# A change to a kernel

A Trainium2 kernel in raw Bass for eight cores. Each change is traced through the code before it is run; then its result is given, and at the end why.

## The inputs

From the reference program:

~~~python
kernel_name = 'mk_macaron_d1_jaxref_1024_b04e4e'
def setup_inputs(seed: int = 0):
    np.random.seed(seed)
    _w = jnp.asarray
    def _L0_attn_setup():
        import jax, jax.numpy as jnp
        import numpy as np
        B, S, D = (2, 2048, 1024)
        H = 16
        K = 21
        HD = D // H
        def _tisa_bias(amplitudes, sharpness, offsets, seq_len):
            rel = jnp.arange(-(seq_len - 1), seq_len, dtype=jnp.float32)
            d = rel[None, None, :] - offsets[:, :, None]
            scores = amplitudes[:, :, None] * jnp.exp(-jnp.abs(sharpness)[:, :, None] * d * d)
            scores = scores.sum(axis=1)
            idx = jnp.arange(seq_len)
            rel_idx = idx[None, :] - idx[:, None] + (seq_len - 1)
            return scores[:, rel_idx]
        key = jax.random.key(seed)
        ks = jax.random.split(key, 7)
        x = jax.random.normal(ks[0], (B, S, D), dtype=jnp.float32)
        w_in = jax.random.normal(ks[1], (D, 3 * D), dtype=jnp.float32) * (1.0 / np.sqrt(D))
        w_gate = jax.random.normal(ks[2], (D, 2 * D), dtype=jnp.float32) * (1.0 / np.sqrt(D))
        b_gate = jnp.zeros((2 * D,), dtype=jnp.float32)
        amplitudes = jax.random.normal(ks[3], (H, K), dtype=jnp.float32) * 0.1
        sharpness = jax.random.uniform(ks[4], (H, K), dtype=jnp.float32, minval=0.05, maxval=0.3)
        max_fv, min_fv = (S // 2, 5)
        offsets = jax.random.uniform(ks[5], (H, K), dtype=jnp.float32, minval=-float(max_fv), maxval=float(max_fv))
        return {'x': x, 'w_in': w_in, 'w_gate': w_gate, 'b_gate': b_gate, 'amplitudes': amplitudes, 'sharpness': sharpness, 'offsets': offsets}
    _L0_attn_in = _L0_attn_setup()
    def _L0_ffn_setup():
        import jax, jax.numpy as jnp
        import numpy as np
        HIDDEN = 1024
        N_ROUTED = 16
        N_SHARED = 2
        TOP_K = 2
        MID_R = HIDDEN // 4
        MID_S = HIDDEN // 2
        key = jax.random.key(seed)
        ks = jax.random.split(key, 8)
        s = 0.02
        return {'x': jax.random.normal(ks[0], (2, 1024, HIDDEN), dtype=jnp.float32), 'router_w': jax.random.normal(ks[1], (HIDDEN, N_ROUTED), dtype=jnp.float32) * s, 'wg_r': jax.random.normal(ks[2], (N_ROUTED, HIDDEN, MID_R), dtype=jnp.float32) * s, 'wu_r': jax.random.normal(ks[3], (N_ROUTED, HIDDEN, MID_R), dtype=jnp.float32) * s, 'wd_r': jax.random.normal(ks[4], (N_ROUTED, MID_R, HIDDEN), dtype=jnp.float32) * s, 'wg_s': jax.random.normal(ks[5], (N_SHARED, HIDDEN, MID_S), dtype=jnp.float32) * s, 'wu_s': jax.random.normal(ks[6], (N_SHARED, HIDDEN, MID_S), dtype=jnp.float32) * s, 'wd_s': jax.random.normal(ks[7], (N_SHARED, MID_S, HIDDEN), dtype=jnp.float32) * s}
    _L0_ffn_in = _L0_ffn_setup()
    _d = {
        "L0_attn_x": _L0_attn_in["x"],
        "L0_attn_w_in": _L0_attn_in["w_in"],
        "L0_attn_w_gate": _L0_attn_in["w_gate"],
        "L0_attn_b_gate": _L0_attn_in["b_gate"],
        "L0_attn_amplitudes": _L0_attn_in["amplitudes"],
        "L0_attn_sharpness": _L0_attn_in["sharpness"],
        "L0_attn_offsets": _L0_attn_in["offsets"],
        "L0_ffn_router_w": _L0_ffn_in["router_w"],
        "L0_ffn_wg_r": _L0_ffn_in["wg_r"],
        "L0_ffn_wu_r": _L0_ffn_in["wu_r"],
        "L0_ffn_wd_r": _L0_ffn_in["wd_r"],
        "L0_ffn_wg_s": _L0_ffn_in["wg_s"],
        "L0_ffn_wu_s": _L0_ffn_in["wu_s"],
        "L0_ffn_wd_s": _L0_ffn_in["wd_s"],
    }
    _x0 = _d["L0_attn_x"]
    _d["L0_attn_x"] = jax.random.normal(jax.random.fold_in(jax.random.key(seed), 1), (8, 2048, 1024), dtype=_x0.dtype)
    del _x0
    return _d
~~~

## The kernel

This version passes the check below. Parts that the changes do not touch are left out, as marked.

~~~python
from contextlib import ExitStack
import numpy as np
import ml_dtypes
import concourse.bass as bass
import concourse.mybir as mybir
from concourse.bass_utils import run_bass_kernel_spmd
F32 = mybir.dt.float32
BF16 = mybir.dt.bfloat16
F16 = mybir.dt.float16
AF = mybir.ActivationFunctionType
ALU = mybir.AluOpType
AXX = mybir.AxisListType.X
S, DM, H, HD = 2048, 1024, 16, 64
NT, NDCH = S // 128, DM // 128
NE, NSH, MIDR, MIDS = 16, 2, 256, 512
TB, NTB = 512, S // 512
NU = NE + 2 * NSH
TAB = 2 * S - 1
NGRP = 8
NBLK = 47
NRING = 3
NXR = 5
EW = 4096
RP = 2048
# ... lines 25 to 34 left out
ENGS = ("tensor", "vector", "scalar", "sync", "gpsimd")
class Ph:
# ... lines 37 to 39 left out
    def wait(self, eng, ev):
        if ev is not None:
            self.items[eng].append(("w", ev))
    def waits(self, eng, evs):
        for ev in evs:
            self.wait(eng, ev)
    def op(self, eng, fn, inc=None, amt=1):
        ev = None
# ... lines 48 to 52 left out
    def dma(self, eng, out, in_, inc, slow=False):
        return self.op(eng, lambda h, o=out, i=in_, s=slow: h.dma_start(
            out=o, in_=i, allow_slow_non_contiguous=s), inc=inc, amt=16)
    def drain(self, eng):
        self.items[eng].append(("o", lambda h: h.drain(), None, 1))
    def emit(self):
        with self.nc.Block() as block:
            for eng in ENGS:
# ... lines 61 to 63 left out
                def run(h, items=items):
                    waited = {}
                    pending = {}
                    def flush():
                        for sname in sorted(pending):
                            v = pending[sname]
                            if waited.get(sname, -1) < v:
# ... lines 71 to 99 left out
def _ap(t, off, dims):
    return bass.AP(t, int(off), [[int(a), int(b)] for a, b in dims])
def build_nc():
# ... lines 103 to 113 left out
    identb_d = nc.dram_tensor("identb", [128, 128], BF16, kind="ExternalInput")
    idf32_d = nc.dram_tensor("idf32", [128, 128], F32, kind="ExternalInput")
    onesf_d = nc.dram_tensor("onesf", [128, 128], F32, kind="ExternalInput")
# ... lines 117 to 119 left out
    out_d = nc.dram_tensor("out", [S, DM], F32, kind="ExternalOutput")
# ... lines 121 to 125 left out
    h_d = nc.dram_tensor("h_scr", [S, DM], BF16)
# ... lines 127 to 132 left out
    names += [f"dh{i}" for i in range(7)]
    names += [f"{k}{i}" for k in ("drl", "dxx", "do") for i in range(4)]
    names += [f"dp{i}_{j}" for i in range(NRING) for j in range(2)]
# ... lines 136 to 141 left out
    with ExitStack() as octx:
        sems = {n: octx.enter_context(nc.semaphore(n)) for n in cnt}
        def SB(ctx, name, shape, dt):
            return ctx.enter_context(nc.sbuf_tensor(name, shape, dt))
# ... lines 146 to 158 stand in the diff
            return ("v", cnt["v"])
        def sev():
            return ("s", cnt["s"])
        def blanket(ph):
            for e in ENGS:
# ... lines 164 to 166 left out
        def ffn_phase(tag):
            with ExitStack() as ctx:
                ph = Ph(nc, sems, cnt)
                blanket(ph)
                first = tag == 0
# ... lines 172 to 181 stand in the diff
                hst = [htb[:, i * DM: i * DM + DM] for i in range(4)]
                hst += [xrb[:, i * DM: i * DM + DM] for i in range(3)]
                xr = [xrb[:, i * DM: i * DM + DM] for i in range(NXR)]
                xTb = sb("xT", 2 * DM, BF16)
                cmp = xTb
                xT = [xTb[:, i * DM: i * DM + DM] for i in range(2)]
                htf = htb[:, :].bitcast(F32)
                yst = [htf[:, i * DM: i * DM + DM] for i in range(2)]
                gs = sb("gs", 2 * TB, BF16)
# ... lines 191 to 194 left out
                hT = blk[:, 4 * MIDR: 6 * MIDR]
                cf = sb("cf", CFN, F32)
                cb = sb("cb", 256, BF16)
                stats = sb("st", NT * 12, F32)
                mv = sb("mv", NT * 2, F32)
# ... lines 200 to 206 stand in the diff
                wk = sb("wk", 256, F32)
                mb = sb("mb", 256, BF16)
                scA = blkf[:, 0:384]
                scB = blkf[:, 384:768]
# ... lines 211 to 224 left out
                pX = PS(ctx, f"f{tag}_pX", [128, DM], BF16)
                pG = PS(ctx, f"f{tag}_pG", [128, 512], F32)
                pY = PS(ctx, f"f{tag}_pY", [128, DM], F32)
                pS = [PS(ctx, f"f{tag}_pS{i}", [128, DM], F32) for i in range(2)]
                pH = pG[:, 0:128].bitcast(BF16)
                def V(fn, *evs):
                    for e in evs:
                        ph.wait("vector", e)
                    return ph.op("vector", fn, inc="v")
                def A(fn, *evs):
                    for e in evs:
                        ph.wait("scalar", e)
                    return ph.op("scalar", fn, inc="s")
                def T(fn, last=True):
                    return ph.op("tensor", fn, inc="t" if last else None)
                x_in_ev = [None] * 4
                ev_tab_out = None
                st_done = {}
                def group_stats(q4):
                    for t in range(q4 * 4, q4 * 4 + 4):
                        for hh in range(2):
                            ev = V(lambda h, t=t, hh=hh: h.bn_stats(
                                out=stats[:, t * 12 + hh * 6: t * 12 + hh * 6 + 6],
                                in_=xt[:, t * DM + hh * 512: t * DM + hh * 512 + 512]),
                                x_in_ev[q4])
                    return ev
                ev_tab_mm = None
                if first:
# ... lines 253 to 308 left out
                    for ch in range(4):
# ... lines 310 to 312 left out
                        for jg in range(3):
                            q = slot[4 + nq % 2]
                            ev = A(lambda h, q=q, ch=ch, jg=jg, n=n: h.activation(
                                out=q[:, 0:n], in_=slot[ch][:, 0:n], func=AF.Square,
                                bias=cpr[:, 6 + jg: 7 + jg]),
                                ev_rel[ch], ev_cp, ev_q[nq % 2])
                            ev = A(lambda h, q=q, jg=jg, n=n: h.activation(
                                out=q[:, 0:n], in_=q[:, 0:n], func=AF.Exp,
                                scale=cpr[:, 3 + jg: 4 + jg]), ev)
# ... lines 322 to 325 left out
                            else:
                                ev_a = V(lambda h, q=q, ac=ac, jg=jg, n=n:
# ... lines 328 to 330 left out
                                    op0=ALU.mult, op1=ALU.add), ev, ev_a)
# ... lines 332 to 337 left out
                        for i in range(2):
                            m = min(512, n - 512 * i)
                            ph.wait("tensor", ev_pe[i])
                            ev = T(lambda h, i=i, m=m, ac=ac: h.matmul(
                                pS[i][0:16, 0:m], reduc, ac[:, 512 * i: 512 * i + m],
                                start=True, stop=True))
                            t_exp.append((ch, i, m, ev))
                        ev_ac[ch % 2] = ev_tab_mm = ev
                        if ch % 2:
                            st_done[ch // 2] = group_stats(ch // 2)
                    for args in t_exp:
                        table_exp(*args)
                    ph.waits("sync", ev_pe)
                    ev_tab_out = ph.dma("sync", etab_d[:, :], etab16[0:16, 0:TAB], "det")
                ev_cf = [ph.dma("sync", cf[:, :], cf_d[:, :], "dx"),
                         ph.dma("sync", cb[:, :], cb_d[:, :], "dx")]
                if first:
                    src_s, src_r, qw = ws_pk, wr_pk, "gpsimd"
# ... lines 356 to 361 stand in the diff
                    return (ph.dma(qw, wsg[:, :], src_s[n, :, 0: 2 * NDCH * MIDS],
                                   f"dsg{tag}"),
                            ph.dma(qw, wsd[:, :], src_s[n, :, 2 * NDCH * MIDS: WSC],
                                   f"dsd{tag}"))
                ws_ev = {0: load_shared(0, [x_in_ev[1]])}
                ph.wait(qw, ev_tab_mm)
                ev_pre = []
                for i in range(NRING):
                    for k in range(3):
                        ev = ph.dma(qw, ring[k][:, i * RP: (i + 1) * RP],
# ... lines 372 to 448 stand in the diff
                        gus = [("gu", n, tb, mc) for mc in range(4)]
                        units += gus[:1]
                        if (n, tb) != (0, 0):
                            pn, pt_ = (n, tb - 1) if tb else (n - 1, NTB - 1)
# ... lines 453 to 463 left out
                x_ev = [None] * NT
                def next_address():
                    if addr_q:
                        ph.op("tensor", addr_q.pop(0))
                def unit_parts():
                    i = uat[0]
                    uat[0] += 1
                    kind, n, tb, k = units[i]
                    sl = i % 2
                    ps = pS[sl]
                    pb = (n * NTB + tb) % 2
                    if kind == "gu":
                        def part0():
                            ph.wait("tensor", s_free[sl])
                            ph.wait("tensor", ws_ev[n][0])
                            for c in range(NDCH):
# ... lines 480 to 486 stand in the diff
                            p_ev[("g", i)] = A(lambda h: h.activation(
                                out=gs[:, sl * TB: sl * TB + TB],
                                in_=ps[:, 0:512], func=AF.Silu), ev, gs_free[sl])
                        def part1():
                            for c in range(NDCH):
# ... lines 492 to 498 stand in the diff
                            gu_last[n] = p_ev[("u", i)] = ev
                        def fin():
                            ev = p_ev[("u", i)]
                            ev = V(lambda h: h.tensor_tensor(
                                out=pbuf[:, (pb * 4 + k) * TB: (pb * 4 + k) * TB + TB],
                                in0=ps[:, 512:1024], in1=gs[:, sl * TB: sl * TB + TB],
                                op=ALU.mult), ev, p_ev[("g", i)],
                                dd_ev.get((n * NTB + tb - 2, 3), ev_tab_out))
                            s_free[sl] = gs_free[sl] = ev
                            p_ev[(n, tb, k)] = ev
                            if (n, tb, k) == (0, NTB - 1, 3):
                                ph.wait(qw, gu_last[0])
                                ws_ev[1] = [ph.dma(
                                    qw, wsg[:, :], src_s[1, :, 0: 2 * NDCH * MIDS],
                                    f"dsg{tag}")]
                    else:
                        tile = tb * 4 + k
                        def half(hv):
                            if hv == 0:
                                ph.wait("tensor", s_free[sl])
                                ph.wait("tensor", ws_ev[n][1])
                                ph.wait("tensor", p_ev[(n, tb, 3)])
                            for mc in range(4):
                                ev = T(lambda h, mc=mc: h.matmul(
                                    ps[:, hv * 512: hv * 512 + 512],
                                    pbuf[:, (pb * 4 + mc) * TB + k * 128:
                                         (pb * 4 + mc) * TB + k * 128 + 128],
# ... lines 526 to 533 left out
                        def fin():
                            ev = dd_ev[(n * NTB + tb, k)]
                            s_free[sl] = V(lambda h: h.scalar_tensor_tensor(
                                out=xt[:, tile * DM: tile * DM + DM], in0=ps[:, :],
                                scalar=0.5, in1=xt[:, tile * DM: tile * DM + DM],
                                op0=ALU.mult, op1=ALU.add), ev, x_ev[tile])
                            x_ev[tile] = s_free[sl]
                            if (n, tb, k) == (0, NTB - 1, 3):
                                ph.wait(qw, ev)
                                ws_ev[1].append(ph.dma(
# ... lines 544 to 546 left out
                def unit():
                    a0, a1, a2, _ = unit_parts()
                    a0()
                    a1()
                    a2()
                ahead = []
                def unit_begin():
                    a0, a1, a2, _ = unit_parts()
                    a0()
                    a1()
                    ahead.append(a2)
                def unit_end():
                    ahead.pop(0)()
                def bc(t, off, dims):
                    return _ap(t, off, [(t.shape[1], 128)] + dims)
# ... lines 562 to 568 stand in the diff
                        out=sm[:, col * 16: col * 16 + 16],
                        in_=bc(src, 0, TE), axis=AXX), ev)
                    ev = V(lambda h: h.tensor_tensor(
                        out=bc(wk, 0, TE), in0=bc(src, 0, TE),
                        in1=bc(sm, col * 16, per_t), op=ALU.is_equal), ev)
                    ev = V(lambda h: h.tensor_tensor(
                        out=bc(wk, 0, TE), in0=bc(wk, 0, TE),
                        in1=bc(cf, CF_REV, per_e), op=ALU.mult), ev, *ev_cf)
# ... lines 577 to 583 left out
                ev_o1 = top(lg, oh1, 0, ev)
                ev = V(lambda h: h.scalar_tensor_tensor(
                    out=lg2[:, :], in0=oh1[:, :], scalar=-1e30, in1=lg[:, :],
                    op0=ALU.mult, op1=ALU.add), ev_o1)
                ev_o2 = top(lg2, oh2, 1, ev)
                ev_mb = V(lambda h: h.tensor_tensor(
                    out=mb[:, :], in0=oh1[:, :], in1=oh2[:, :], op=ALU.add), ev_o2)
# ... lines 591 to 595 left out
                ph.wait("tensor", ev_hf)
# ... lines 597 to 790 left out
                def gather(b):
                    ph.wait("gpsimd", ev_idx)
                    ph.wait("gpsimd", tr_ev.get(b - NXR))
# ... lines 794 to 798 left out
                def transp(b):
                    ph.wait("tensor", xg_ev[b])
                    ph.wait("tensor", xT_ev.get(b - 1, ev_hf))
# ... lines 802 to 839 left out
                def block_g(b):
# ... lines 841 to 843 left out
                    ph.waits("tensor", st_ev.get(b - 2, []))
                    ph.wait("tensor", hc_ev.get(b - 1, ev_pgfree[0]))
# ... lines 846 to 870 left out
                def block_d(b):
                    k = b % 2
                    ph.wait("tensor", hc_ev[b])
                    ph.wait("tensor", yc_ev.get(b - 1, ev_sl))
                    for hv in range(2):
                        for m in range(2):
                            ev = T(lambda h, hv=hv, m=m: h.matmul(
# ... lines 878 to 881 left out
                                last=(m == 1 and hv == 1))
# ... lines 883 to 900 left out
                for b in range(NBLK):
# ... lines 902 to 908 left out
                    while uat[0] < len(units) and budget >= ucost[units[uat[0]][0]] / 2:
                        budget -= ucost[units[uat[0]][0]]
                        a0, a1, a2, _ = unit_parts()
# ... lines 912 to 933 left out
                def cgather(j):
                    t, k = j // 2, j % 2
                    ph.wait("gpsimd", cd_ev.get(j - 8))
# ... lines 937 to 953 left out
                for u in range(rest):
                    unit()
                    goal = max(0, (u - 1) * 24 // rest) if u + 1 < rest else 32
                    while done < goal:
# ... lines 958 to 961 left out
                if not first:
                    for t in range(NT):
                        ph.wait("sync", x_ev[t])
                        if t % 4 == 3:
                            ev = ph.dma(
                                "sync",
                                _ap(out_d, (t - 3) * 128 * DM,
                                    [(DM, 128), (128 * DM, 4), (1, DM)]),
                                _ap(xt, (t - 3) * DM,
                                    [(NT * DM, 128), (DM, 4), (1, DM)]), f"do{t // 4}")
                            out_ev.append(ev)
                    ph.waits("sync", out_ev)
                    ph.op("sync", lambda h: h.nop())
                ph.emit()
        def attn_phase():
            with ExitStack() as ctx:
                ph = Ph(nc, sems, cnt)
                blanket(ph)
# ... lines 980 to 985 stand in the diff
                ebuf = sb("e", 2 * EW, F16)
                wpart = [sb(f"w{k}", NDCH * 128, BF16) for k in range(3)]
                pexp = sb("pexp", 2 * 1024, BF16)
                pt = sb("pt", 4 * 1024, BF16)
                num_sb = sb("num", 512, F32)
# ... lines 991 to 1000 left out
                stats = sb("st", NT * 12, F32)
                mv = sb("mv", NT * 2, F32)
                vtmp = sb("vt_", NT, F32)
                rstd = sb("rs", NT, F32)
                negmr = sb("nm", NT, F32)
                htb = [pt[:, i * DM: i * DM + DM] for i in range(4)]
                p_s = PS(ctx, "at_ps", [128, 2 * 1024], F32)
                p_n = PS(ctx, "at_pn", [128, 512], F32)
                p_d = PS(ctx, "at_pd", [128, 512], F32)
                p_f = PS(ctx, "at_pf", [128, 2 * 512], F32)
                def V(fn, *evs):
                    ph.waits("vector", evs)
                    return ph.op("vector", fn, inc="v")
                def A(fn, *evs):
                    ph.waits("scalar", evs)
                    return ph.op("scalar", fn, inc="s")
                def G(fn, *evs):
                    ph.waits("gpsimd", evs)
                    return ph.op("gpsimd", fn, inc="g")
                def T(fn, last=True):
                    return ph.op("tensor", fn, inc="t" if last else None)
                def D(eng, out, in_, inc, *evs):
                    ph.waits(eng, evs)
# ... lines 1024 to 1058 left out
                ln_free = [None] * 4
                tr_ev = {}
                hf_ev = {}
                for q4 in range(4):
                    ts = range(q4 * 4, q4 * 4 + 4)
# ... lines 1064 to 1068 left out
                    for t in ts:
                        ev_mv = V(lambda h, t=t: h.bn_aggr(
                            out=mv[:, t * 2: t * 2 + 2],
                            in_=stats[:, t * 12: t * 12 + 12]), ev)
                    c4 = slice(q4 * 4, q4 * 4 + 4)
# ... lines 1074 to 1079 left out
                    ev_rs = A(lambda h, c4=c4: h.activation(
                        out=rstd[:, c4], in_=vtmp[:, c4], func=AF.Sqrt), ev)
                    ev_nm = V(lambda h, q4=q4, c4=c4: h.scalar_tensor_tensor(
# ... lines 1083 to 1086 left out
                    for t in ts:
                        ev_ap = A(lambda h, t=t: h.activation(
                            out=htb[t % 4], in_=xt[:, t * DM: t * DM + DM],
                            func=AF.Identity, bias=negmr[:, t: t + 1],
                            scale=rstd[:, t: t + 1]), ev_nm, ev_rs, tr_ev.get(t - 4))
                        ph.wait("tensor", ev_ap)
                        ph.wait("tensor", ln_free[t % 4])
                        pl = p_s[:, (t % 4) * 512: (t % 4) * 512 + 512].bitcast(BF16)
# ... lines 1095 to 1121 left out
                def project(g, part, tch):
                    st = {}
                    def piece(i):
                        if i == 0:
# ... lines 1126 to 1129 left out
                            for t in range(4):
                                ph.wait("tensor", hf_ev[tch * 4 + t])
                        b = st["b"]
                        if part < 2:
                            for c in (2 * i, 2 * i + 1):
                                ev = T(lambda h, c=c: h.matmul(
# ... lines 1136 to 1139 left out
                                    last=c == NDCH - 1)
                        else:
                            t = tch * 4 + i
                            for c in range(NDCH):
                                ev = T(lambda h, c=c: h.matmul(
# ... lines 1145 to 1148 left out
                                    last=c == NDCH - 1)
# ... lines 1150 to 1153 left out
                    def evac():
# ... lines 1155 to 1176 left out
                        if tch == 3 and part < 2:
# ... lines 1178 to 1180 left out
                            ph.wait("sync", sc_last.get(g - 2))
# ... lines 1182 to 1199 left out
                def norms(g):
# ... lines 1201 to 1256 left out
                    def evac3():
# ... lines 1258 to 1260 left out
                        last = [ev, None]
# ... lines 1262 to 1306 left out
                NS = NGRP * 64
                exp_ev = {}
                mul_ev = {}
                blk_ev = {}
                copy_ev = [None, None]
# ... lines 1312 to 1317 left out
                def scores(s):
                    g, qg, c2, hd = step_of(s)
                    o = kqv(g)
                    base, mb = hd * 64, 64 - hd * 64
                    ph.wait("tensor", exp_ev.get(s - 2))
# ... lines 1323 to 1328 left out
                    if s < 2:
                        for t in range(4):
                            ph.wait("tensor", ln_free[t])
# ... lines 1332 to 1348 left out
                def multiply(s):
                    g, qg, c2, hd = step_of(s)
# ... lines 1351 to 1362 left out
                def pv_num(k):
# ... lines 1364 to 1366 left out
                    if c2 == 0:
                        ph.wait("tensor", copy_ev[0])
                        ph.wait("tensor", v_ev[g])
                    for j in range(2):
                        for hd in range(2):
                            vo = (g % 2) * S + (2 * c2 + j) * 128 + hd * 64
                            po = ((2 * k + hd) % 4) * 1024 + j * 512
                            ev = T(lambda h, hd=hd, vo=vo, po=po, j=j: h.matmul(
# ... lines 1375 to 1377 left out
                                last=(j == 1 and hd == 1))
                    return ev
                def pv_den(k):
                    g, qg, c2, _ = step_of(2 * k)
                    if c2 == 0:
                        ph.wait("tensor", copy_ev[1])
                        if k == 0:
                            ph.wait("tensor", ev_on)
                    for j in range(2):
                        for hd in range(2):
                            po = ((2 * k + hd) % 4) * 1024 + j * 512
                            r = 32 * (2 * j + hd)
                            ev = T(lambda h, po=po, r=r: h.matmul(
                                p_d[r: r + 32, :], on32[:, :], pt[:, po: po + 512],
                                start=(c2 == 0), stop=(c2 == 7)),
                                last=(j == 1 and hd == 1))
                    blk_ev[k] = ev
                    pv_last[g] = ev
                def finish(k, s):
# ... lines 1397 to 1432 left out
                    def scale():
# ... lines 1434 to 1443 left out
                while s < NS + 6 + 15:
# ... lines 1445 to 1458 left out
                    if s >= 4 and k < NS // 2:
                        first = k % 8 == 0
# ... lines 1461 to 1488 left out
                    if s == NS - 64:
                        wg_ev = []
                        for c in range(NDCH):
                            wg_ev.append(D(
                                "gpsimd", hf[:, c * S: c * S + S],
                                w_gate[c * 128: c * 128 + 128, :], "dwg",
                                *[w_used[p] for p in range(3)]))
                        bias = kq[:, 0: 2 * 2 * DM].bitcast(F32)
                        ev_bias = D("sync", bias[:, :],
                                    _ap(b_gate, 0, [(0, 128), (1, 2 * DM)]), "dx",
                                    sc_last[NGRP - 2])
                    s += 1
                while pieces:
# ... lines 1502 to 1505 left out
                g_free = [exp_ev[NS - 2], exp_ev[NS - 1], f_free[0]]
                ph.wait("tensor", f_free[1])
                for e in wg_ev:
                    ph.wait("tensor", e)
                ph.wait("vector", sc_last[NGRP - 1])
                ph.wait("vector", ev_bias)
# ... lines 1512 to 1517 stand in the diff
                        p2 = it % 2
                        ph.wait("tensor", g_free[it % 3])
                        if hv == 0 and t % 4 == 3:
                            for g in range(NGRP):
                                ph.wait("tensor", af_ev[(g, 3 - t // 4)])
                        for part in (1, 0):
                            for c in range(NDCH):
                                ev = T(lambda h, c=c, part=part, t=t, hv=hv,
                                       pb=pb: h.matmul(
                                    pb[:, part * 512: part * 512 + 512],
                                    af[:, c * S + t * 128: c * S + t * 128 + 128],
                                    hf[:, c * S + part * DM + hv * 512:
                                       c * S + part * DM + hv * 512 + 512],
                                    start=(c == 0), stop=(c == NDCH - 1)),
                                    last=c == NDCH - 1)
# ... lines 1533 to 1535 left out
                        a2 = gt[:, p2 * 1024: p2 * 1024 + 512]
                        s2 = sg[:, p2 * 512: p2 * 512 + 512]
                        ev_g = V(lambda h, pb=pb, hv=hv, g2=g2: h.tensor_tensor(
                            out=g2, in0=pb[:, 512:1024],
                            in1=bias[:, DM + hv * 512: DM + hv * 512 + 512],
                            op=ALU.add), ev_g, sg_ev[p2])
                        sg_ev[p2] = A(lambda h, s2=s2, g2=g2: h.activation(
                            out=s2, in_=g2, func=AF.Sigmoid), ev_g, am_ev.get(it - 2),
                            mul_ev[NS - 1])
                        ev_a = V(lambda h, pb=pb, hv=hv, a2=a2: h.tensor_tensor(
                            out=a2, in0=pb[:, 0:512],
                            in1=bias[:, hv * 512: hv * 512 + 512], op=ALU.add), ev,
                            am_ev.get(it - 2))
                        g_free[it % 3] = ev_a
# ... lines 1550 to 1559 stand in the diff
        attn_phase()
        ffn_phase(1)
    return nc
_CACHE = {}
def _consts():
    if "c" not in _CACHE:
        rel = (np.arange(TAB, dtype=np.float32) - (S - 1))
        ind2 = np.zeros((128, 2), dtype=ml_dtypes.bfloat16)
# ... lines 1568 to 1581 left out
        cf[:, CF_K3:CF_K3 + 5] = NRING * np.arange(1, 6)
# ... lines 1583 to 1642 left out
~~~

## The check

Each version is built for the chip and then run in the instruction-level simulator with its race detector on. The run must end, and the outputs must be finite and agree with the reference within bounds. A version can fail by a data race, a semaphore race, a deadlock, NaN or inf, wrong values, a read of memory that it has not written, or a refusal by the build. The simulator fills memory that was never written with NaN and refuses most reads of bytes that still belong to an earlier tile.

## Change 1, to the kernel above

~~~diff
--- before.py
+++ after.py
@@ -146,13 +146,14 @@
         def PS(ctx, name, shape, dt):
             return ctx.enter_context(nc.psum_tensor(name, shape, dt))
         xt = SB(octx, "xt", [128, NT * DM], F32)
-        hf = SB(octx, "hf", [128, NDCH * S], BF16)
         identb = SB(octx, "identb_s", [128, 128], BF16)
-        idf32 = SB(octx, "idf32_s", [128, 128], F32)
-        onesf = SB(octx, "onesf_s", [128, 128], F32)
+        idones = SB(octx, "idones_s", [128, 256], F32)
+        idf32 = idones[:, 0:128]
+        onesf = idones[:, 128:256]
         sel = SB(octx, "sel_s", [128, 2], F32)
         ind2 = SB(octx, "ind2_s", [128, 2], BF16)
         rw_im = SB(octx, "rw_im", [128, NDCH * NE], BF16)
+        late = {}
         def tev():
             return ("t", cnt["t"])
         def vev():
@@ -172,10 +173,18 @@
                 AX = [(1, 128)]
                 def sb(name, cols, dt):
                     return SB(ctx, f"f{tag}_{name}", [128, cols], dt)
-                ring = [sb(f"ring{k}", NRING * RP, BF16) for k in range(3)]
+                ro = NRING * RP
+                if first:
+                    hx = hf = sb("hf", NDCH * S, BF16)
+                    ring = [sb("ring0", ro, BF16), sb("ring1", ro, BF16)]
+                    pbuf = sb("p", 2 * 4 * TB, BF16)
+                else:
+                    ring = [sb("ring0", ro, BF16), sb("ring1", ro, BF16)]
+                    pbuf = sb("p", NDCH * S - 2 * ro, BF16)
+                    hx = sb("hT", NDCH * S, BF16)
+                ring.append(sb("ring2", ro, BF16))
                 wsg = sb("wsg", 2 * NDCH * MIDS, BF16)
                 wsd = sb("wsd", 4 * DM, BF16)
-                pbuf = sb("p", 2 * 4 * TB, BF16)
                 xrb = sb("xr", NXR * DM, BF16)
                 htb = sb("ht", 4 * DM, BF16)
                 rhsb = xrb
@@ -200,7 +209,7 @@
                 vtmp = sb("vt", NT, F32)
                 rstd = sb("rs", NT, F32)
                 negmr = sb("nm", NT, F32)
-                lg = sb("lg", 256, F32)
+                lg = sb("lg", 256, F32) if first else idones
                 lg2 = sb("lg2", 256, F32)
                 oh1 = sb("oh1", 256, F32)
                 oh2 = sb("oh2", 256, F32)
@@ -356,6 +365,8 @@
                 else:
                     src_s, src_r, qw = wsb_d, wrb_d, "sync"
                     ph.wait(qw, ("dcv", cnt["dcv"]))
+                    for e in ENGS:
+                        ph.waits(e, late["hd"])
                 def load_shared(n, evs):
                     for e in evs:
                         ph.wait(qw, e)
@@ -372,77 +383,83 @@
                                     src_r[i, :, k * RP: (k + 1) * RP],
                                     f"dp{i}_{tag}")
                     ev_pre.append(ev)
-                pL = [pX, pY[:, 0:512].bitcast(BF16)]
-                ln_free = [None, None]
-                hd_ev = []
-                ht_tr = []
-                hf_ev = []
-                def logits(t):
-                    ph.wait("tensor", hf_ev[t])
-                    for c in range(NDCH):
-                        ev = T(lambda h, t=t, c=c: h.matmul(
-                            pG[:, t * 16: t * 16 + 16],
-                            hf[:, c * S + t * 128: c * S + t * 128 + 128],
-                            rw_im[:, c * 16: c * 16 + 16],
-                            start=(c == 0), stop=(c == NDCH - 1)),
-                            last=(c == NDCH - 1 and t == NT - 1))
-                    return ev
-                def group_scale(q4):
-                    ev = st_done[q4] if q4 in st_done else group_stats(q4)
-                    for t in range(q4 * 4, q4 * 4 + 4):
-                        ev_mv = V(lambda h, t=t: h.bn_aggr(
-                            out=mv[:, t * 2: t * 2 + 2],
-                            in_=stats[:, t * 12: t * 12 + 12]), ev)
-                    c4 = slice(q4 * 4, q4 * 4 + 4)
-                    ev = V(lambda h, q4=q4, c4=c4: h.tensor_scalar(
-                        out=vtmp[:, c4],
-                        in0=_ap(mv, q4 * 8 + 1, [(NT * 2, 128), (2, 4)]),
-                        scalar1=1e-5, scalar2=None, op0=ALU.add), ev_mv)
-                    ev = V(lambda h, c4=c4: h.reciprocal(
-                        out=vtmp[:, c4], in_=vtmp[:, c4]), ev)
-                    ev_rs = A(lambda h, c4=c4: h.activation(
-                        out=rstd[:, c4], in_=vtmp[:, c4], func=AF.Sqrt), ev)
-                    ev_nm = V(lambda h, q4=q4, c4=c4: h.scalar_tensor_tensor(
-                        out=negmr[:, c4],
-                        in0=_ap(mv, q4 * 8, [(NT * 2, 128), (2, 4)]),
-                        scalar=-1.0, in1=rstd[:, c4],
-                        op0=ALU.mult, op1=ALU.mult), ev_rs)
-                    return ev_nm, ev_rs
-                nx = group_scale(0)
-                for q4 in range(4):
-                    ts = range(q4 * 4, q4 * 4 + 4)
-                    ev_nm, ev_rs = nx
-                    if q4 < 3:
-                        nx = group_scale(q4 + 1)
-                    for t in ts:
-                        sl = t % 7
-                        if t >= 7:
-                            ph.wait("scalar", ht_tr[t - 7])
-                            ph.wait("scalar", hd_ev[t - 7])
-                        ev_ap = A(lambda h, t=t, sl=sl: h.activation(
-                            out=hst[sl], in_=xt[:, t * DM: t * DM + DM],
-                            func=AF.Identity, bias=negmr[:, t: t + 1],
-                            scale=rstd[:, t: t + 1]), ev_nm, ev_rs)
-                        ph.wait("sync", ev_ap)
-                        hd_ev.append(ph.dma("sync", h_d[t * 128: t * 128 + 128, :],
-                                            hst[sl], f"dh{sl}"))
-                        ph.wait("tensor", ev_ap)
-                        ph.wait("tensor", ln_free[t % 2])
+                def norm_phase():
+                    pL = [pX, pY[:, 0:512].bitcast(BF16)]
+                    ln_free = [None, None]
+                    hd_ev = []
+                    ht_tr = []
+                    hf_ev = []
+                    def logits(t):
+                        ph.wait("tensor", hf_ev[t])
                         for c in range(NDCH):
-                            ev = T(lambda h, sl=sl, c=c, t=t: h.transpose(
-                                pL[t % 2][:, c * 128: c * 128 + 128],
-                                hst[sl][:, c * 128: c * 128 + 128],
-                                identb[:, :]), last=c == NDCH - 1)
-                        ht_tr.append(ev)
-                        ev_hf = V(lambda h, t=t: h.tensor_copy(
-                            out=_ap(hf, t * 128,
-                                    [(NDCH * S, 128), (S, NDCH), (1, 128)]),
-                            in_=pL[t % 2][:, 0:DM]), ev)
-                        ln_free[t % 2] = ev_hf
-                        hf_ev.append(ev_hf)
-                        if t:
-                            logits(t - 1)
-                ev_lg = logits(NT - 1)
+                            ev = T(lambda h, t=t, c=c: h.matmul(
+                                pG[:, t * 16: t * 16 + 16],
+                                hf[:, c * S + t * 128: c * S + t * 128 + 128],
+                                rw_im[:, c * 16: c * 16 + 16],
+                                start=(c == 0), stop=(c == NDCH - 1)),
+                                last=(c == NDCH - 1 and t == NT - 1))
+                        return ev
+                    def group_scale(q4):
+                        ev = st_done[q4] if q4 in st_done else group_stats(q4)
+                        for t in range(q4 * 4, q4 * 4 + 4):
+                            ev_mv = V(lambda h, t=t: h.bn_aggr(
+                                out=mv[:, t * 2: t * 2 + 2],
+                                in_=stats[:, t * 12: t * 12 + 12]), ev)
+                        c4 = slice(q4 * 4, q4 * 4 + 4)
+                        ev = V(lambda h, q4=q4, c4=c4: h.tensor_scalar(
+                            out=vtmp[:, c4],
+                            in0=_ap(mv, q4 * 8 + 1, [(NT * 2, 128), (2, 4)]),
+                            scalar1=1e-5, scalar2=None, op0=ALU.add), ev_mv)
+                        ev = V(lambda h, c4=c4: h.reciprocal(
+                            out=vtmp[:, c4], in_=vtmp[:, c4]), ev)
+                        ev_rs = A(lambda h, c4=c4: h.activation(
+                            out=rstd[:, c4], in_=vtmp[:, c4], func=AF.Sqrt), ev)
+                        ev_nm = V(lambda h, q4=q4, c4=c4: h.scalar_tensor_tensor(
+                            out=negmr[:, c4],
+                            in0=_ap(mv, q4 * 8, [(NT * 2, 128), (2, 4)]),
+                            scalar=-1.0, in1=rstd[:, c4],
+                            op0=ALU.mult, op1=ALU.mult), ev_rs)
+                        return ev_nm, ev_rs
+                    nx = group_scale(0)
+                    for q4 in range(4):
+                        ts = range(q4 * 4, q4 * 4 + 4)
+                        ev_nm, ev_rs = nx
+                        if q4 < 3:
+                            nx = group_scale(q4 + 1)
+                        for t in ts:
+                            sl = t % 7
+                            if t >= 7:
+                                ph.wait("scalar", ht_tr[t - 7])
+                                ph.wait("scalar", hd_ev[t - 7])
+                            ev_ap = A(lambda h, t=t, sl=sl: h.activation(
+                                out=hst[sl], in_=xt[:, t * DM: t * DM + DM],
+                                func=AF.Identity, bias=negmr[:, t: t + 1],
+                                scale=rstd[:, t: t + 1]), ev_nm, ev_rs)
+                            ph.wait("sync", ev_ap)
+                            hd_ev.append(ph.dma("sync", h_d[t * 128: t * 128 + 128, :],
+                                                hst[sl], f"dh{sl}"))
+                            ph.wait("tensor", ev_ap)
+                            ph.wait("tensor", ln_free[t % 2])
+                            for c in range(NDCH):
+                                ev = T(lambda h, sl=sl, c=c, t=t: h.transpose(
+                                    pL[t % 2][:, c * 128: c * 128 + 128],
+                                    hst[sl][:, c * 128: c * 128 + 128],
+                                    identb[:, :]), last=c == NDCH - 1)
+                            ht_tr.append(ev)
+                            ev_hf = V(lambda h, t=t: h.tensor_copy(
+                                out=_ap(hf, t * 128,
+                                        [(NDCH * S, 128), (S, NDCH), (1, 128)]),
+                                in_=pL[t % 2][:, 0:DM]), ev)
+                            ln_free[t % 2] = ev_hf
+                            hf_ev.append(ev_hf)
+                            if t:
+                                logits(t - 1)
+                    ev_lg = logits(NT - 1)
+                    return hd_ev, ev_hf, ev_lg
+                if first:
+                    hd_ev, ev_hf, ev_lg = norm_phase()
+                else:
+                    hd_ev, ev_hf, ev_lg = late["hd"], None, None
                 units = []
                 for n in range(NSH):
                     for tb in range(NTB):
@@ -480,7 +497,7 @@
                                 ev = T(lambda h, c=c: h.matmul(
                                     ps[:, 0:512],
                                     wsg[:, c * MIDS + k * 128: c * MIDS + k * 128 + 128],
-                                    hf[:, c * S + tb * TB: c * S + tb * TB + TB],
+                                    hx[:, c * S + tb * TB: c * S + tb * TB + TB],
                                     start=(c == 0), stop=(c == NDCH - 1)),
                                     last=c == NDCH - 1)
                                 next_address()
@@ -492,7 +509,7 @@
                                 o = NDCH * MIDS + c * MIDS + k * 128
                                 ev = T(lambda h, c=c, o=o: h.matmul(
                                     ps[:, 512:1024], wsg[:, o: o + 128],
-                                    hf[:, c * S + tb * TB: c * S + tb * TB + TB],
+                                    hx[:, c * S + tb * TB: c * S + tb * TB + TB],
                                     start=(c == 0), stop=(c == NDCH - 1)),
                                     last=c == NDCH - 1)
                                 next_address()
@@ -562,7 +579,10 @@
                 TE = [(16, 16), (1, 16)]
                 per_t = [(1, 16), (0, 16)]
                 per_e = [(0, 16), (1, 16)]
-                ev = V(lambda h: h.tensor_copy(out=lg[:, :], in_=pG[:, 0:256]), ev_lg)
+                if first:
+                    ev = V(lambda h: h.tensor_copy(out=lg[:, :], in_=pG[:, 0:256]), ev_lg)
+                else:
+                    ev = None
                 ev_lgc = ev
                 def top(src, dst, col, ev):
                     ev = V(lambda h: h.reduce_max(
@@ -980,6 +1000,7 @@
                 KQ = 7 * 1024
                 def sb(name, cols, dt):
                     return SB(ctx, f"at_{name}", [128, cols], dt)
+                hf = sb("hf", NDCH * S, BF16)
                 af = sb("af", NDCH * S, BF16)
                 kq = sb("kq", 2 * KQ, BF16)
                 vt = sb("vt", 2 * S, BF16)
@@ -1512,6 +1533,78 @@
                 sg_ev = [None, None]
                 am_ev = {}
                 it = 0
+                pl = p_n[:, :].bitcast(BF16)
+                n_free = copy_ev[0]
+                hd_ev, nt_ev, nf_ev = {}, {}, {}
+                turn_to = []
+                to_norm = []
+                def logits(t):
+                    ph.wait("tensor", nf_ev[t])
+                    if len(nf_ev) == 1:
+                        ph.wait("tensor", copy_ev[1])
+                    for c in range(NDCH):
+                        ev = T(lambda h, c=c: h.matmul(
+                            p_d[:, t * 16: t * 16 + 16],
+                            af[:, c * S + t * 128: c * S + t * 128 + 128],
+                            rw_im[:, c * 16: c * 16 + 16],
+                            start=(c == 0), stop=(c == NDCH - 1)),
+                            last=c == NDCH - 1)
+                    return ev
+                def normalize(t, ev_nm, ev_rs):
+                    sl = t % 4
+                    ev = A(lambda h: h.activation(
+                        out=htb[sl], in_=xt[:, t * DM: t * DM + DM],
+                        func=AF.Identity, bias=negmr[:, t: t + 1],
+                        scale=rstd[:, t: t + 1]), ev_nm, ev_rs,
+                        nt_ev.get(t + 4), hd_ev.get(t + 4), blk_ev[NS // 2 - 1])
+                    ph.wait("sync", ev)
+                    hd_ev[t] = ph.dma("sync", h_d[t * 128: t * 128 + 128, :],
+                                      htb[sl], f"dh{sl}")
+                    ph.wait("tensor", ev)
+                    ph.wait("tensor", n_free if t == NT - 1 else nf_ev[t + 1])
+                    for c in range(NDCH):
+                        ev = T(lambda h, c=c: h.transpose(
+                            pl[:, c * 128: c * 128 + 128],
+                            htb[sl][:, c * 128: c * 128 + 128],
+                            identb[:, :]), last=c == NDCH - 1)
+                    nt_ev[t] = ev
+                    turn_to.append(t)
+                def keep_turned():
+                    t = turn_to.pop(0)
+                    nf_ev[t] = V(lambda h: h.tensor_copy(
+                        out=_ap(af, t * 128, [(NDCH * S, 128), (S, NDCH), (1, 128)]),
+                        in_=pl[:, :]), nt_ev[t])
+                def group_scale(q4, ev):
+                    for t in range(q4 * 4, q4 * 4 + 4):
+                        ev = V(lambda h, t=t: h.bn_aggr(
+                            out=mv[:, t * 2: t * 2 + 2],
+                            in_=stats[:, t * 12: t * 12 + 12]), ev)
+                    c4 = slice(q4 * 4, q4 * 4 + 4)
+                    ev = V(lambda h: h.tensor_scalar(
+                        out=vtmp[:, c4],
+                        in0=_ap(mv, q4 * 8 + 1, [(mv.shape[1], 128), (2, 4)]),
+                        scalar1=1e-5, scalar2=None, op0=ALU.add), ev)
+                    ev = V(lambda h: h.reciprocal(
+                        out=vtmp[:, c4], in_=vtmp[:, c4]), ev)
+                    ev_rs = A(lambda h: h.activation(
+                        out=rstd[:, c4], in_=vtmp[:, c4], func=AF.Sqrt), ev)
+                    ev_nm = V(lambda h: h.scalar_tensor_tensor(
+                        out=negmr[:, c4],
+                        in0=_ap(mv, q4 * 8, [(mv.shape[1], 128), (2, 4)]),
+                        scalar=-1.0, in1=rstd[:, c4],
+                        op0=ALU.mult, op1=ALU.mult), ev_rs)
+                    for t in reversed(range(q4 * 4, q4 * 4 + 4)):
+                        to_norm.append((t, ev_nm, ev_rs))
+                def norm_step():
+                    if turn_to:
+                        keep_turned()
+                        t = turn_last[0]
+                        if t is not None:
+                            turn_last[1] = logits(t)
+                        turn_last[0] = min(nf_ev)
+                    if to_norm:
+                        normalize(*to_norm.pop(0))
+                turn_last = [None, None]
                 for t in reversed(range(NT)):
                     for hv in range(2):
                         pb = banks[it % 3]
@@ -1550,10 +1643,23 @@
                         am_ev[it] = V(lambda h, a2=a2, s2=s2: h.tensor_tensor(
                             out=a2, in0=a2, in1=s2, op=ALU.mult), ev_a, sg_ev[p2])
                         xo = t * DM + hv * 512
-                        V(lambda h, a2=a2, xo=xo: h.tensor_tensor(
+                        ev_x = V(lambda h, a2=a2, xo=xo: h.tensor_tensor(
                             out=xt[:, xo: xo + 512], in0=xt[:, xo: xo + 512],
                             in1=a2, op=ALU.add), am_ev[it])
                         it += 1
+                        if hv == 0:
+                            norm_step()
+                    for hh in range(2):
+                        ev = V(lambda h, t=t, hh=hh: h.bn_stats(
+                            out=stats[:, t * 12 + hh * 6: t * 12 + hh * 6 + 6],
+                            in_=xt[:, t * DM + hh * 512: t * DM + hh * 512 + 512]), ev_x)
+                    if t % 4 == 0:
+                        group_scale(t // 4, ev)
+                while to_norm or turn_to:
+                    norm_step()
+                ev = logits(turn_last[0])
+                V(lambda h: h.tensor_copy(out=idones[:, :], in_=p_d[:, 0:256]), ev)
+                late["hd"] = [hd_ev[t] for t in range(4)]
                 ph.emit()
         out_ev = []
         ffn_phase(0)
~~~

### Trace

1. Hunks in order.
- Outer: `hf` leaves octx. `idf32` and `onesf` become halves of `idones` [128,256] F32. `late` is added.
- ffn buffers: phase 0 has hf, ring0, ring1, p, ring2. Phase 1 has ring0, ring1, p, hT, ring2.
- `lg` is `idones` in phase 1.
- Phase 1 has every engine wait on `late["hd"]`, placed after `ev_cf`.
- The LN and logits code is wrapped in `norm_phase()` and runs only in phase 0.
- The gu matmuls read `hx`. The copy of pG to lg runs only in phase 0.
- attn: own `hf`; helpers that use p_n, p_d, pt (as `htb`), af and dh0..3; calls in the gate loop; a final copy of p_d to `idones`.

2. Does hT land on attn's af? NDCH*S is 16384 bf16, 32768 bytes. In phase 1, ring0 and ring1 take 2*12288 = 24576 bytes and pbuf takes 16384-12288 = 4096 elements, 8192 bytes, 32768 in total. Thus hT starts where `af` does, provided both contexts allocate in order from one base. pbuf holds 4096 elements, exactly the 2*4*TB it needs. The totals per phase hardly change, so space is closed.

3. Which tiles does `norm_step` process? Group 3 is scaled after t=12. The step at t=11 normalizes 15. t=10 keeps 15, finds `turn_last[0]` None, then normalizes 14. t=9 keeps 14, runs logits(15), normalizes 13. t=7 keeps 12, runs logits(13), normalizes 11. t=0 normalizes 4. The while loop then normalizes 3, 2, 1, 0, keeps 0 and runs logits(1), and `logits(turn_last[0])` is logits(0). All 16 tiles are written to p_d, 16*16 = 256 columns.

4. Does overwriting af hurt the gate? Gate matmuls of tile t read `af[:, c * S + t * 128 ...]`. `keep_turned` for t follows the bn_stats, group_scale, A and transpose chain, and that chain starts from `ev_x`, which waited on the gate matmuls of both halves. It is closed by `ev_x` and `ev_nm`.

5. Is the p_d wait reached? `if len(nf_ev) == 1` guards `copy_ev[1]`. The step-3 trace shows logits first called after 14 is kept or later, with `nf_ev` at least 2 long, so the wait is never emitted. Does the last denominator read remain unordered? logits waits nf_ev[15], a late vector event, whose transpose waited on a late scalar event. A copy on either vector or scalar is an earlier FIFO entry there, and the Trainium skill says GpSimd cannot read PSUM. The missing wait is harmless.

6. p_n: the transpose of tile 15 waits `n_free`, later ones wait nf_ev[t+1]. Each nf_ev exists because `keep_turned` precedes `normalize` in a step. The eight bf16 transposes of 128 columns fill one 2 KiB bank. The three gate banks are guarded by exp_ev[NS-2], exp_ev[NS-1] and f_free[0], which points at p_s and p_f. The logits groups in p_d run one after another, so a later start clears only bits.

7. pt as `htb`: A waits blk_ev[NS//2-1], nt_ev[t+4] and hd_ev[t+4]. Slots 3,2,1,0 are last used by t=3,2,1,0. Semaphores dh0..3 increment in order, since the A op waits for the previous DMA and sync waits for that A op. No semaphore race appears.

8. Statistics: each bn_aggr waits the previous event, Sqrt waits the reciprocal, and negmr waits rstd. `t` is bound by default where it changes. `pl` was reassigned per tile in the passing LN loop, so the lambdas there have to have bound it. PE, V and A waits all point to earlier entries, so no cycle appears.

9. `idones` as lg: the final V write waits on logits(0), after all PE use in attn. Whether ffn phase 1 still reads idf32 or onesf lies in lines left out (597 to 790). In phase 1 `ev` is None, and `wait` accepts None. The phases also have `blanket` at their start, whose body is left out; helpers `vev` and `sev` return engine counters.

10. Who waits for the last four h_d DMAs, which read pt? Nothing in attn does; `late["hd"]` exports them. Phase 1 waits after `ev_cf = [ph.dma("sync", cf...), ph.dma("sync", cb...)]`. Do cf or cb overlap pt? Bytes from the common base in attn: hf 32768, af 65536, kq +28672 = 94208, vt +8192 = 102400, e +16384 = 118784, three w +6144 = 124928, pexp +4096 = 129024, so pt is 129024..137216, and slot 0 is 129024..131072.

11. Same for phase 1: hT ends at 65536, ring2 77824, wsg +16384 = 94208, wsd +8192 = 102400, xr +10240 = 112640, ht +8192 = 120832, xT +4096 = 124928, gs +2048 = 126976. Then comes blk; its `4 * MIDR: 6 * MIDR` slice and blkf up to 768 F32 imply at least 3072 bytes, so cf starts near 130048 if lines 191 to 194 allocate nothing else. That is inside slot 0, the source of the very last DMA (t=0).

12. Does anything order that DMA's read before the cf write? No wait seen on the sync engine implies that dh0 reached its count. Both DMAs issue from sync, but the Trainium skill says that DMAs from one queue are not ordered and only the completion semaphore orders them. In the passing version this gap did not arise, as attn issued no h_d stores. The dh waits come one statement after cf and cb. Ring, wsg and wsd loads come after them and are closed.

13. h_d gathers in phase 1: gpsimd also waits `late["hd"]`, so that RAW is closed. h_d writes in attn follow phase 0's gathers, whose data PE consumed.

14. Weighing: the leading fault is the cf/cb DMA write over htb slot 0 or its neighbours while the t=0 store may still read them, a data race. It rests on the unseen size of blk and on `blanket` not covering dh semaphores; the separate `late` waits suggest that it does not. The other risk is idf32 or onesf used in phase 1, which would give wrong values. The forecast is a data race, with moderate confidence.

Verdict before the run: it fails with a data race (chance of passing: 42 in 100).

### Result

The version read memory that it had not written, or went out of bounds.

~~~text
RuntimeError: Attempt to read data for sbuf tensor f1_hT (id: 82) accessed memory that's potentially conflicting with
  - at_af (line 145, 
~~~

## Trying a fix

The message, cut after `at_af (line 145,`, refuses a read through `f1_hT` (id 82) of bytes still held by `at_af`. In attn, `keep_turned` writes the turned rows through `af`. Phase 1 allocates `hx = sb("hT", ...)` at the same offset, 2*12288 + 8192 = 32768 bytes, and no phase 1 instruction writes it before the gu matmuls read it. Equal addresses do not hand over ownership. The `hx = sb("hT", ...)` line sets it off. One repair is one tensor that lives across attn and phase 1; opened after `ffn_phase(0)`, it costs phase 0 nothing and keeps both totals. Separately, the cf and cb loads precede the `late["hd"]` waits, although the last stores may still read pt there; those waits have to come first.

~~~diff
--- before.py
+++ after.py
@@ -171,4 +171,7 @@
                 blanket(ph)
                 first = tag == 0
+                if not first:
+                    for e in ENGS:
+                        ph.waits(e, late["hd"])
                 AX = [(1, 128)]
                 def sb(name, cols, dt):
@@ -182,5 +185,5 @@
                     ring = [sb("ring0", ro, BF16), sb("ring1", ro, BF16)]
                     pbuf = sb("p", NDCH * S - 2 * ro, BF16)
-                    hx = sb("hT", NDCH * S, BF16)
+                    hx = late["af"]
                 ring.append(sb("ring2", ro, BF16))
                 wsg = sb("wsg", 2 * NDCH * MIDS, BF16)
@@ -366,6 +369,4 @@
                     src_s, src_r, qw = wsb_d, wrb_d, "sync"
                     ph.wait(qw, ("dcv", cnt["dcv"]))
-                    for e in ENGS:
-                        ph.waits(e, late["hd"])
                 def load_shared(n, evs):
                     for e in evs:
@@ -1002,5 +1003,5 @@
                     return SB(ctx, f"at_{name}", [128, cols], dt)
                 hf = sb("hf", NDCH * S, BF16)
-                af = sb("af", NDCH * S, BF16)
+                af = late["af"]
                 kq = sb("kq", 2 * KQ, BF16)
                 vt = sb("vt", 2 * S, BF16)
@@ -1664,4 +1665,5 @@
         out_ev = []
         ffn_phase(0)
+        late["af"] = SB(octx, "af", [128, NDCH * S], BF16)
         attn_phase()
         ffn_phase(1)
~~~

Writer and reader now name one tensor, so its bytes never change owner. It takes 32768 bytes below both later phases, which each drop an equal tensor, so the space totals stay. The earlier waits put the last h_d stores before any phase 1 write, cf and cb included, and add no cycle. The main remaining risk is a left-out phase 1 read of `idf32` or `onesf` after `idones` receives the logits, which would give wrong values. Chance of passing: 77 in 100.

The patched version passed the check.

The run bears out that with one outer tensor, written and read as `late["af"]`, the read is no longer refused; the patched version was not run on a chip. Apart from tensor placement and the moved waits, the program does the same work on the same data, so as to the reported fault the patch satisfies the checker's ownership rule rather than removing an error that a chip is shown to meet. "those waits have to come first" is not shown: no run tested the moved `late["hd"]` waits alone, and any overlap of cf or cb with pt is a guess at left-out lines.

## Why change 1 failed

The check's stated rule decides: most reads of bytes that still belong to an earlier tile are refused. Before the change `hf` was one tensor in `octx`, and phase 1 wrote it itself before its gu matmuls.

On a chip the failing version would likely read the right bytes, since the addresses coincide and PE already waited for every `nf_ev` in attn's `logits`; not run.

The trace in hindsight. Step 2 asked "Does hT land on attn's af?", computed 32768 on both sides and ended "space is closed". It took the address match as sufficient and never asked who writes `hT` under that name.

Steps 10 to 12 and 14 made a race between the `cf`/`cb` loads and the `htb` store the leading fault. The failing run stopped at another fault, but sync issues the `cf` and `cb` loads ahead of the wsg load that the gu matmuls wait for, and no race was reported on them; the patched version moves the `late["hd"]` waits ahead of `ev_cf`. Its base also rested on an unprinted size of `blk`; whether the bytes overlap stays open.

Step 9 left open a phase 1 use of `idf32` or `onesf`; the pass shows no wrong values from one.

Step 5's finding that the `copy_ev[1]` wait is never emitted is right: the first `logits` call sees two entries in `nf_ev`. Its argument that this is harmless does not lean on the engine of the unprinted copy: it covers vector and scalar, and GpSimd cannot read PSUM.

To carry over. When a change hands data from one phase to the next through a second tensor placed at the same address, look for a write under the reader's own name; under this checker matching byte sums do not make the bytes its own.
